# A change to a kernel

A Trainium2 kernel in Tile. Each change is traced through the code before it is run; then its result is given, and at the end why.

## The inputs

From the reference program:

~~~python
kernel_name = 'mk_conv_seq_d1_conv_nchw512_10f044'
def setup_inputs(seed: int = 0):
    np.random.seed(seed)
    _w = jnp.asarray
    def _rec_inputs():
        import jax
        import jax.numpy as jnp
        _gk = jax.random.key(seed)
        x = 7.22e-05 + 1 * jax.random.normal(jax.random.fold_in(_gk, 1), (16, 512, 32, 32), jnp.float32)
        return x
    x = _rec_inputs()
    def _L0_conv_setup():
        import jax, jax.numpy as jnp
        import numpy as np
        NUM_HEADS = 4
        NUM_GROUPS = 8
        EPS = 1e-05
        key = jax.random.key(seed)
        ks = jax.random.split(key, 4)
        b, c, h, w = (16, 512, 32, 32)
        x = jax.random.normal(ks[0], (b, c, h, w), dtype=jnp.float32)
        norm_gamma = jnp.ones((c,), dtype=jnp.float32)
        norm_beta = jnp.zeros((c,), dtype=jnp.float32)
        qkv_w = jax.random.normal(ks[1], (3 * c, c), dtype=jnp.float32) * c ** (-0.5)
        qkv_b = jnp.zeros((3 * c,), dtype=jnp.float32)
        proj_w = jax.random.normal(ks[2], (c, c), dtype=jnp.float32) * c ** (-0.5)
        proj_b = jnp.zeros((c,), dtype=jnp.float32)
        return {'x': x, 'norm_gamma': norm_gamma, 'norm_beta': norm_beta, 'qkv_w': qkv_w, 'qkv_b': qkv_b, 'proj_w': proj_w, 'proj_b': proj_b}
    _L0_conv_all = _L0_conv_setup()
    _L0_conv_in = {k: v for k, v in _L0_conv_all.items() if k in ('norm_gamma', 'norm_beta', 'qkv_w', 'qkv_b', 'proj_w', 'proj_b', )}
    del _L0_conv_all
    return {
        "x": x,
        "L0_conv_norm_gamma": _L0_conv_in["norm_gamma"],
        "L0_conv_norm_beta": _L0_conv_in["norm_beta"],
        "L0_conv_qkv_w": _L0_conv_in["qkv_w"],
        "L0_conv_qkv_b": _L0_conv_in["qkv_b"],
        "L0_conv_proj_w": _L0_conv_in["proj_w"],
        "L0_conv_proj_b": _L0_conv_in["proj_b"],
    }
~~~

## The kernel

This version passes the check below. Parts that the changes do not touch are left out, as marked.

~~~python
import math
from contextlib import ExitStack
import concourse.bass as bass
import concourse.tile as tile
from concourse import mybir
from concourse.bass import ds, ts
from concourse.masks import make_identity
from concourse._compat import with_exitstack
F32 = mybir.dt.float32
I32 = mybir.dt.int32
AF = mybir.ActivationFunctionType
ALU = mybir.AluOpType
AX = mybir.AxisListType
P = 128
HEADS = 4
GROUPS = 8
EPS = 1e-5
BLK = 32
# ... lines 19 to 25 stand in the diff
        nc = self.nc
        st = self.gn.tile([P, self.n // HALF, 6], F32, tag="st", name="st")
        for h in range(self.n // HALF):
            nc.vector.bn_stats(st[:, h, :], x[:, ts(h, HALF)])
        nc.vector.bn_aggr(mv[:, c, :], st.rearrange("p h s -> p (h s)"))
    def group(self, mv):
# ... lines 32 to 38 stand in the diff
        d = gn.tile([P, k], F32, tag="d", name="d")
        nc.vector.tensor_sub(d, mean, mu)
        d2 = gn.tile([P, k], F32, tag="d2", name="d2")
# ... lines 42 to 51 stand in the diff
        nc.vector.tensor_mul(sc, rstd, self.gamma)
        return mu, sc
    def apply(self, xn, x, mu, sc, c, on_scalar):
        nc, beta = self.nc, self.beta[:, c : c + 1]
        nc.vector.tensor_scalar(
            xn, x, mu[:, c : c + 1], sc[:, c : c + 1], ALU.subtract, ALU.mult
        )
        if on_scalar:
            nc.scalar.activation(xn, xn, AF.Identity, bias=beta)
        else:
            nc.vector.tensor_scalar(xn, xn, beta, None, ALU.add)
@with_exitstack
def attention_block(
    ctx: ExitStack,
    tc: tile.TileContext,
    x: bass.AP,
    gamma: bass.AP,
    beta: bass.AP,
    qkv_wT: bass.AP,
    qk_b: bass.AP,
    v_b: bass.AP,
    proj_wT: bass.AP,
    proj_b: bass.AP,
    out: bass.AP,
):
    nc = tc.nc
    B, C, N = x.shape
    NCC = C // P
    NH2 = N // HALF
    NB = N // P
    GC = C // GROUPS
    SCALE = 1.0 / math.sqrt(C // HEADS)
    assert C // HEADS == P and P % GC == 0 and GC % 32 == 0 and NCC == 4 and NH2 == 2
    dims = (B, C, N, NCC, NH2, NB, GC, SCALE)
    const = ctx.enter_context(tc.tile_pool(name="const", bufs=1))
    avg = const.tile([P, P], F32, name="avg")
    neghalf = const.tile([P, NCC], F32, name="neghalf")
    gamma_sb = const.tile([P, NCC], F32, name="gamma_sb")
    beta_sb = const.tile([P, NCC], F32, name="beta_sb")
    qkb_sb = const.tile([P, 2 * NCC], F32, name="qkb_sb")
    vb_sb = const.tile([P, NCC], F32, name="vb_sb")
    projb_sb = const.tile([P, NCC], F32, name="projb_sb")
    flag = const.tile([1, 1], I32, name="flag")
    consts = (avg, neghalf, gamma_sb, beta_sb, qkb_sb, vb_sb, projb_sb)
    sources = (gamma, beta, qkv_wT, qk_b, v_b, proj_wT, proj_b)
    with ExitStack() as fast:
        fast_path(fast, tc, x, sources, out, consts, flag, dims)
    redo = nc.values_load(flag[0:1, 0:1], min_val=0, max_val=1,
                          skip_runtime_bounds_check_because="a comparison's result: 0 or 1")
    with tc.If(redo > 0):
        with ExitStack() as general:
            general_path(general, tc, x, sources, out, consts, dims)
FACTORS = {
# ... lines 105 to 149 stand in the diff
            xs[b, c] = xpool.tile([P, N], F32, tag="x", name=f"x_{b}_{c}")
# ... lines 151 to 195 stand in the diff
            for r in range(2) for h in range(2)
        }
        b["t1"] = b["b12"]
        for n in ("t2", "t3", "t4"):
            b[n] = [
                tpool.tile([P, HALF], F32, tag=f"{prefix}{n}{k}", name=f"{prefix}{n}{k}")
# ... lines 202 to 335 stand in the diff
    def scores(s):
        b, h, j = where(s)
        sc = ps_s.tile([P, N], F32, tag="s", name=f"s_{s}")
        for half in range(NH2):
            nc.tensor.matmul(
                sc[:, ts(half, HALF)], ks[b, h][:, ts(j, P)], qs[b, h][:, ts(half, HALF)],
                start=True, stop=True,
            )
        ps[s] = ppool.tile([P, N], F32, tag="p", name=f"p_{s}")
        nc.scalar.activation(ps[s], sc, AF.Exp, scale=SCALE)
        if j == 1:
            tot[b, h] = lpool.tile([P, N], F32, tag="tot", name=f"tot_{b}_{h}")
            nc.vector.tensor_add(tot[b, h], ps[s - 1], ps[s])
        elif j > 1:
            nc.vector.tensor_add(tot[b, h], tot[b, h], ps[s])
    def denominators(b, h):
        t = tot.pop((b, h))
        tt = lpool.tile([P, N // BLK, BLK], F32, tag="tt", name=f"tt_{b}_{h}")
        nc.vector.transpose(tt.rearrange("p c m -> p (c m)"), t)
        part = lpool.tile([P, N // BLK], F32, tag="part", name=f"part_{b}_{h}")
        nc.vector.tensor_reduce(part, tt, AX.X, ALU.add)
        l = lpool.tile([BLK, 4, BLK], F32, tag="l", name=f"l_{b}_{h}")
        nc.vector.tensor_add(l[:, 0, :], part[ts(0, BLK), :], part[ts(1, BLK), :])
        nc.vector.tensor_add(l[:, 1, :], part[ts(2, BLK), :], part[ts(3, BLK), :])
        nc.vector.tensor_add(l[:, 2, :], l[:, 0, :], l[:, 1, :])
        nc.vector.transpose(l[:, 3, :], l[:, 2, :])
        r = lpool.tile([BLK, BLK], F32, tag="r", bufs=2, name=f"r_{b}_{h}")
        nc.vector.reciprocal(r, l[:, 3, :])
        row = dpool.tile([1, N], F32, tag="row", name=f"row_{b}_{h}")
        nc.sync.dma_start(row.rearrange("o (c i) -> (o c) i", i=BLK), r)
        rinv[b, h] = lpool.tile([P, N], F32, tag="rinv", name=f"rinv_{b}_{h}")
        nc.sync.dma_start(rinv[b, h], row.to_broadcast((P, N)))
        worst = lpool.tile([BLK, BLK], F32, tag="worst", name=f"worst_{b}_{h}")
        i = b * HEADS + h
        nc.vector.scalar_tensor_tensor(
            worst, l[:, 3, :], 1.0, r, ALU.mult, ALU.max, accum_out=spans[:, i : i + 1]
        )
    def weighted_sum(s):
        b, h, j = where(s)
        p = ps.pop(s)
        if j == 0:
            po[b, h] = ps_o.tile([P, N], F32, tag="o", name=f"po_{b}_{h}")
        for half in range(NH2):
            nc.tensor.matmul(
                po[b, h][:, ts(half, HALF)], vs[b, h // 2][:, h % 2, j, :], p[:, ts(half, HALF)],
                start=(j == 0), stop=(j == NB - 1),
# ... lines 382 to 442 stand in the diff
        if s < steps:
            b, h, j = where(s)
            if j == 0:
                plan = plan_head(b, h)
# ... lines 447 to 454 stand in the diff
            weighted_sum(s - 1)
    total = gn.tile([BLK, 1], F32, tag="total", name="total")
    nc.vector.tensor_reduce(total, spans, AX.X, ALU.add)
    most = ps_s.tile([P, N], F32, tag="s", name="most")
    nc.tensor.matmul(most[:1, :1], total, ones, start=True, stop=True)
# ... lines 460 to 469 stand in the diff
    qkv_wT, proj_wT = sources[2], sources[5]
    avg, neghalf, gamma_sb, beta_sb, qkb_sb, vb_sb, projb_sb = consts
    pool = ctx.enter_context(tc.tile_pool(name="g_one", bufs=1))
    work = ctx.enter_context(tc.tile_pool(name="g_two", bufs=2))
    ps_s = ctx.enter_context(tc.tile_pool(name="g_ps_s", bufs=2, space=bass.MemoryType.PSUM))
    ps_t = ctx.enter_context(tc.tile_pool(name="g_ps_t", bufs=2, space=bass.MemoryType.PSUM))
    ps_a = ctx.enter_context(tc.tile_pool(name="g_ps_a", bufs=2, space=bass.MemoryType.PSUM))
    ident = pool.tile([P, P], F32, name="ident")
    make_identity(nc, ident)
    wqkv = [pool.tile([P, 3 * C], F32, name=f"gw_{c}") for c in range(NCC)]
    wproj = [pool.tile([P, C], F32, name=f"gwp_{c}") for c in range(NCC)]
    for c in range(NCC):
        nc.sync.dma_start(wqkv[c], qkv_wT[ts(c, P), :])
        nc.sync.dma_start(wproj[c], proj_wT[ts(c, P), :])
    norm = Norm(nc, work, ps_a, avg, neghalf, gamma_sb, beta_sb, NCC, N)
    def product(lhs, rhs):
        acc = ps_a.tile([P, HALF], F32, tag="acc", name="g_acc")
        for c in range(NCC):
            nc.tensor.matmul(acc, lhs(c), rhs(c), start=(c == 0), stop=(c == NCC - 1))
        return acc
    with tc.For_i(0, B, 1) as b:
        xs = [pool.tile([P, N], F32, name=f"gx_{c}") for c in range(NCC)]
        xn = [pool.tile([P, N], F32, name=f"gxn_{c}") for c in range(NCC)]
        vs = [pool.tile([P, C], F32, name=f"gv_{j}") for j in range(NB)]
        q = [pool.tile([P, N], F32, name=f"gq_{w}") for w in range(2)]
        o = [pool.tile([P, N], F32, name=f"go_{h}") for h in range(HEADS)]
        mv = work.tile([P, NCC, 2], F32, tag="mv", name="g_mv")
        for c in range(NCC):
            nc.sync.dma_start(xs[c], x[ds(b, 1), ts(c, P), :].rearrange("b p n -> (b p) n"))
            norm.chunk(mv, xs[c], c)
        mu, sc = norm.group(mv)
        for c in range(NCC):
            norm.apply(xn[c], xs[c], mu, sc, c, False)
        for j in range(NB):
            acc = product(lambda c: xn[c][:, ts(j, P)], lambda c: wqkv[c][:, 2 * C : 3 * C])
            nc.scalar.copy(vs[j], acc)
        for h in range(HEADS):
            for w in range(2):
                i = w * HEADS + h
                for half in range(NH2):
                    acc = product(
                        lambda c: wqkv[c][:, ts(i, P)], lambda c: xn[c][:, ts(half, HALF)]
                    )
                    nc.scalar.activation(
                        q[w][:, ts(half, HALF)], acc, AF.Identity, bias=qkb_sb[:, i : i + 1]
                    )
            for qb in range(NB):
                s = ps_s.tile([P, N], F32, tag="s", name="g_s")
                for half in range(NH2):
                    nc.tensor.matmul(
                        s[:, ts(half, HALF)], q[0][:, ts(qb, P)], q[1][:, ts(half, HALF)],
                        start=True, stop=True,
                    )
                nmax = work.tile([P, 1], F32, tag="nmax", name="g_nmax")
                nc.vector.tensor_reduce(nmax, s, AX.X, ALU.max, negate=True)
                nc.vector.tensor_scalar_mul(nmax, nmax, SCALE)
                p = work.tile([P, N], F32, tag="p", name="g_p")
                l = work.tile([P, 1], F32, tag="l", name="g_l")
                nc.scalar.activation(p, s, AF.Exp, bias=nmax, scale=SCALE, accum_out=l)
                rinv = work.tile([P, 1], F32, tag="rinv", name="g_rinv")
                nc.vector.reciprocal(rinv, l)
                nc.vector.tensor_scalar_mul(p, p, rinv)
                pT = work.tile([P, NB, P], F32, tag="pT", name="g_pT")
                for g in range(NB // 4):
                    t = ps_t.tile([P, 4, P], F32, tag="t", name="g_t")
                    for i in range(4):
                        nc.tensor.transpose(t[:, i, :], p[:, ts(4 * g + i, P)], ident)
                    nc.vector.tensor_copy(pT[:, 4 * g : 4 * g + 4, :], t)
                acc = ps_a.tile([P, HALF], F32, tag="acc", name="g_po")
                for j in range(NB):
                    nc.tensor.matmul(
                        acc[:, :P], vs[j][:, ts(h, P)], pT[:, j, :],
                        start=(j == 0), stop=(j == NB - 1),
                    )
                nc.scalar.copy(o[h][:, ts(qb, P)], acc[:, :P])
        for i in range(NCC):
            for half in range(NH2):
                acc = product(lambda c: wproj[c][:, ts(i, P)], lambda c: o[c][:, ts(half, HALF)])
                y = work.tile([P, HALF], F32, tag="y", name="g_y")
                nc.vector.scalar_tensor_tensor(
                    y, acc, projb_sb[:, i : i + 1], xs[i][:, ts(half, HALF)], ALU.add, ALU.add
                )
                nc.sync.dma_start(
                    out[ds(b, 1), ts(i, P), ts(half, HALF)].rearrange("b p n -> (b p) n"), y
                )
def kernel(**inputs):
# ... lines 556 to 563 left out
    b, c, h, w = x.shape
    qkv_b = a("L0_conv_qkv_b")
    arrays = {
        "x": np.ascontiguousarray(x.reshape(b, c, h * w)),
        "gamma": columns(a("L0_conv_norm_gamma")),
        "beta": columns(a("L0_conv_norm_beta")),
        "qkv_wT": np.ascontiguousarray(a("L0_conv_qkv_w").T),
        "qk_b": columns(qkv_b[: 2 * c]),
        "v_b": columns(qkv_b[2 * c :]),
        "proj_wT": np.ascontiguousarray(a("L0_conv_proj_w").T),
        "proj_b": columns(a("L0_conv_proj_b")),
    }
    nc = bacc.Bacc("TRN2", target_bir_lowering=False, num_devices=1)
    args = [
        nc.dram_tensor(f"in_{n}", v.shape, mybir.dt.from_np(v.dtype), kind="ExternalInput").ap()
        for n, v in arrays.items()
    ]
    args.append(nc.dram_tensor("out_y", (b, c, h * w), F32, kind="ExternalOutput").ap())
# ... lines 582 to 584 left out
    return r.results[0]["out_y"].reshape(b, c, h, w)
~~~

## The check

Each version is built for the chip and then run in the instruction-level simulator with its race detector on. The run must end, and the outputs must be finite and agree with the reference within bounds. A version can fail by a data race, a semaphore race, a deadlock, NaN or inf, wrong values, a read of memory that it has not written, or a refusal by the build. The simulator fills memory that was never written with NaN and refuses most reads of bytes that still belong to an earlier tile. Tile gives a tile its slot at its first write; tiles of one tag take their slots in the order in which the code first writes them, while other ready work may be reordered; a deadlock over slots is found when the kernel is built.

## Change 1, to the kernel above

~~~diff
--- before.py
+++ after.py
@@ -19,7 +19,8 @@
 HALF = 512
 LIMIT = 1e20
 class Norm:
-    def __init__(self, nc, gn, ps, avg, neghalf, gamma, beta, ncc, n):
+    def __init__(self, nc, gn, ps, avg, neghalf, gamma, beta, ncc, n, tag="acc"):
+        self.tag = tag
         self.nc, self.gn, self.ps, self.avg, self.neghalf = nc, gn, ps, avg, neghalf
         self.gamma, self.beta, self.ncc, self.n = gamma, beta, ncc, n
     def chunk(self, mv, x, c):
@@ -32,7 +33,7 @@
         nc, gn, k = self.nc, self.gn, self.ncc
         mean = gn.tile([P, k], F32, tag="mean", name="mean")
         nc.vector.tensor_copy(mean, mv[:, :, 0])
-        pm = self.ps.tile([P, HALF], F32, tag="acc", name="pm")
+        pm = self.ps.tile([P, HALF], F32, tag=self.tag, name="pm")
         nc.tensor.matmul(pm[:, :k], self.avg, mean, start=True, stop=True)
         mu = gn.tile([P, k], F32, tag="mu", name="mu")
         nc.vector.tensor_copy(mu, pm[:, :k])
@@ -42,10 +43,10 @@
         nc.vector.tensor_mul(d2, d, d)
         v = gn.tile([P, k], F32, tag="vv", name="vv")
         nc.vector.tensor_add(v, d2, mv[:, :, 1])
-        pv = self.ps.tile([P, HALF], F32, tag="acc", name="pv")
+        pv = self.ps.tile([P, HALF], F32, tag=self.tag, name="pv")
         nc.tensor.matmul(pv[:, :k], self.avg, v, start=True, stop=True)
         ve = gn.tile([P, k], F32, tag="ve", name="ve")
-        nc.vector.tensor_scalar_add(ve, pv[:, :k], EPS)
+        self.last = nc.vector.tensor_scalar_add(ve, pv[:, :k], EPS)
         rstd = gn.tile([P, k], F32, tag="rstd", name="rstd")
         nc.gpsimd.tensor_tensor(rstd, ve, self.neghalf, ALU.pow)
         sc = gn.tile([P, k], F32, tag="sc", name="sc")
@@ -105,45 +106,40 @@
     1: ("a11", "b11"), 2: ("a12", "b21"), 3: ("s4", "b22"), 4: ("a22", "t4"),
     5: ("s1", "t1"), 6: ("s2", "t2"), 7: ("s3", "t3"),
 }
+SLOTS = {"a11": 0, "a12": 1, "a21": 2, "s3": 2, "a22": 3, "s1": 4, "s2": 5, "s4": 6}
 KC = 2
-def sums_of_a(eng, a, cols):
-    for k in range(KC):
-        def at(n):
-            return a[n][k][:, cols]
-        eng.tensor_add(at("s1"), at("a21"), at("a22"))
-        eng.tensor_sub(at("s3"), at("a11"), at("a21"))
-        eng.tensor_sub(at("s2"), at("s1"), at("a11"))
-        eng.tensor_sub(at("s4"), at("a12"), at("s2"))
-def sums_of_b(eng, b):
-    for k in range(KC):
-        eng.tensor_sub(b["t3"][k], b["b22"][k], b["b12"][k])
-        eng.tensor_sub(b["t1"][k], b["b12"][k], b["b11"][k])
-        eng.tensor_sub(b["t2"][k], b["b22"][k], b["t1"][k])
-        eng.tensor_sub(b["t4"][k], b["b21"][k], b["t2"][k])
+Q = 256
+OUTER = ((1, 5), (2, 6), (7, 4), (3,))
+ORDER = (1, 2, 6, 5, 7, 4, 3)
 def fast_path(ctx, tc, x, sources, out, consts, flag, dims):
     nc = tc.nc
     B, C, N, NCC, NH2, NB, GC, SCALE = dims
     gamma, beta, qkv_wT, qk_b, v_b, proj_wT, proj_b = sources
     avg, neghalf, gamma_sb, beta_sb, qkb_sb, vb_sb, projb_sb = consts
     HC = C // 2
-    wpool = ctx.enter_context(tc.tile_pool(name="w", bufs=1))
+    PAIRS = HEADS // 2
+    DRAM, PSUM = bass.MemoryType.DRAM, bass.MemoryType.PSUM
+    one = ctx.enter_context(tc.tile_pool(name="one", bufs=1))
+    wpool = ctx.enter_context(tc.tile_pool(name="w", bufs=2))
     xpool = ctx.enter_context(tc.tile_pool(name="x", bufs=NCC))
     tpool = ctx.enter_context(tc.tile_pool(name="t", bufs=1))
-    qkpool = ctx.enter_context(tc.tile_pool(name="qk", bufs=2))
+    rpool = ctx.enter_context(tc.tile_pool(name="r", bufs=1))
+    qkpool = ctx.enter_context(tc.tile_pool(name="qk", bufs=4))
     vpool = ctx.enter_context(tc.tile_pool(name="v", bufs=3))
     opool = ctx.enter_context(tc.tile_pool(name="o", bufs=HEADS + 1))
     ppool = ctx.enter_context(tc.tile_pool(name="p", bufs=3))
     lpool = ctx.enter_context(tc.tile_pool(name="l", bufs=1))
-    upool = ctx.enter_context(tc.tile_pool(name="u", bufs=1))
+    upool = ctx.enter_context(tc.tile_pool(name="u", bufs=2))
     ypool = ctx.enter_context(tc.tile_pool(name="y", bufs=4))
     gn = ctx.enter_context(tc.tile_pool(name="gn", bufs=2))
-    dpool = ctx.enter_context(tc.tile_pool(name="rows", bufs=4, space=bass.MemoryType.DRAM))
-    ps_s = ctx.enter_context(tc.tile_pool(name="ps_s", bufs=2, space=bass.MemoryType.PSUM))
-    ps_o = ctx.enter_context(tc.tile_pool(name="ps_o", bufs=1, space=bass.MemoryType.PSUM))
-    ps_a = ctx.enter_context(tc.tile_pool(name="ps_a", bufs=2, space=bass.MemoryType.PSUM))
-    spans = wpool.tile([BLK, B * HEADS], F32, name="spans")
-    ones = wpool.tile([BLK, 1], F32, name="ones")
-    xs, xb, vs, qs, ks, os_ = {}, {}, {}, {}, {}, {}
+    dpool = ctx.enter_context(tc.tile_pool(name="rows", bufs=4, space=DRAM))
+    kept = ctx.enter_context(tc.tile_pool(name="kept", bufs=1, space=DRAM))
+    ps_s = ctx.enter_context(tc.tile_pool(name="ps_s", bufs=2, space=PSUM))
+    ps_o = ctx.enter_context(tc.tile_pool(name="ps_o", bufs=1, space=PSUM))
+    ps_a = ctx.enter_context(tc.tile_pool(name="ps_a", bufs=1, space=PSUM))
+    spans = one.tile([BLK, B * HEADS], F32, name="spans")
+    ones = one.tile([BLK, 1], F32, name="ones")
+    xs, xb, vs, qs, ks, os_, ob = {}, {}, {}, {}, {}, {}, {}
     mvs, scaled = {}, {}
     def load_x(b):
         for c in range(NCC):
@@ -151,45 +147,38 @@
             eng = (nc.sync, nc.scalar)[c % 2] if b == 0 else nc.sync
             eng.dma_start(xs[b, c], x[b, ts(c, P), :])
     load_x(0)
+    primer = one.tile([BLK, 1], F32, name="primer")
+    nc.vector.memset(ones, 1.0)
+    nc.scalar.activation(primer, ones, AF.Exp)
     nc.vector.memset(avg, 0.0)
     for g in range(P // GC):
         nc.vector.memset(avg[ts(g, GC), ts(g, GC)], 1.0 / GC)
     nc.vector.memset(neghalf, -0.5)
-    nc.vector.memset(ones, 1.0)
-    for t, src in ((gamma_sb, gamma), (beta_sb, beta), (qkb_sb, qk_b)):
+    for t, src in (
+        (gamma_sb, gamma), (beta_sb, beta), (qkb_sb, qk_b), (vb_sb, v_b), (projb_sb, proj_b)
+    ):
         nc.scalar.dma_start(t, src)
-    def w_tiles(name, cols, dma, blocks):
-        w = {}
-        for n in ("a11", "a12", "a21", "a22", "s1", "s2", "s4"):
-            w[n] = [wpool.tile([P, cols], F32, name=f"{name}_{n}_{k}") for k in range(KC)]
-        w["s3"] = w["a21"]
-        for n, src in blocks:
-            for k in range(KC):
-                dma.dma_start(w[n][k], src[ts(k, P), :])
-        return w
-    def blocks_of(first, second):
-        return [
-            ("a11", first[: C // 2, :]), ("a12", first[C // 2 :, :]),
-            ("a21", second[: C // 2, :]), ("a22", second[C // 2 :, :]),
-        ]
-    wqk = w_tiles("wqk", C, nc.sync, blocks_of(qkv_wT[:, 0:C], qkv_wT[:, C : 2 * C]))
-    wv = w_tiles(
-        "wv", HC, nc.scalar,
-        blocks_of(qkv_wT[:, 2 * C : 2 * C + HC], qkv_wT[:, 2 * C + HC : 3 * C]),
-    )
-    nc.scalar.dma_start(vb_sb, v_b)
-    nc.scalar.dma_start(projb_sb, proj_b)
-    wp = w_tiles("wp", HC, nc.scalar, blocks_of(proj_wT[:, 0:HC], proj_wT[:, HC:C]))
-    norm = Norm(nc, gn, ps_a, avg, neghalf, gamma_sb, beta_sb, NCC, N)
+    norm = Norm(nc, gn, ps_a, avg, neghalf, gamma_sb, beta_sb, NCC, N, "y")
     def stats_chunk(b, c):
         if c == 0:
             mvs[b] = gn.tile([P, NCC, 2], F32, tag="mv", name=f"mv_{b}")
         norm.chunk(mvs[b], xs[b, c], c)
     def stats_group(b):
-        scaled[b] = norm.group(mvs.pop(b))
+        mu, sc = norm.group(mvs.pop(b))
+        nmu = None
+        if b > 0:
+            nmu = gn.tile([P, NCC], F32, tag="nmu", name=f"nmu_{b}")
+            nc.vector.tensor_scalar_mul(nmu, mu, -1.0)
+        scaled[b] = mu, sc, nmu
     def normalise(b, c, half=None):
         t = xs[b, c] if half is None else xs[b, c][:, ts(half, HALF)]
-        norm.apply(t, t, *scaled[b], c, True)
+        mu, sc, nmu = scaled[b]
+        if nmu is None:
+            norm.apply(t, t, mu, sc, c, True)
+        else:
+            i = slice(c, c + 1)
+            nc.scalar.activation(t, t, AF.Identity, bias=nmu[:, i])
+            nc.scalar.activation(t, t, AF.Identity, bias=beta_sb[:, i], scale=sc[:, i])
     def halves(tiles, prefix):
         b = {
             f"b{r + 1}{h + 1}": [tiles[2 * r + k][:, ts(h, HALF)] for k in range(KC)]
@@ -202,134 +191,297 @@
                 for k in range(KC)
             ]
         return b
+    def sums_of_b(b, rows=(1, 2), chunks=range(KC)):
+        def sub(o, i, j):
+            for k in chunks:
+                nc.vector.tensor_sub(b[o][k], b[i][k], b[j][k])
+        if 1 in rows:
+            sub("t1", "b12", "b11")
+        if 2 in rows:
+            sub("t2", "b22", "t1")
+            sub("t3", "t2", "b11")
+            sub("t4", "b21", "t2")
     def x_sums(b):
         xb[b] = halves([xs[b, c] for c in range(NCC)], "x")
-        sums_of_b(nc.vector, xb[b])
-    def quad(name, mm, results, shape=None):
-        banks = {}
-        def bank(i):
-            banks[i] = ps_a.tile([P, HALF], F32, tag="acc", name=f"{name}_{i}")
-            return banks[i]
+        sums_of_b(xb[b])
+    def o_blocks(b):
+        ob[b] = halves([os_[b, h] for h in range(HEADS)], "o")
+    def raw_blocks(site):
+        if site == "proj":
+            first, second = proj_wT[:, 0:HC], proj_wT[:, HC:C]
+        else:
+            first = qkv_wT[:, site * Q : (site + 1) * Q]
+            second = qkv_wT[:, C + site * Q : C + (site + 1) * Q]
+        return {
+            "a11": first[: C // 2, :], "a12": first[C // 2 :, :],
+            "a21": second[: C // 2, :], "a22": second[C // 2 :, :],
+        }
+    def load_block(dst, src):
+        to = dst.rearrange("p (r k) d -> p r k d", k=KC)
+        for k in range(KC):
+            nc.sync.dma_start(
+                to[:, :, k, :], src[ts(k, P), :].rearrange("p (r d) -> p r d", d=P)
+            )
+    stage, store = {}, {}
+    for site in (*range(PAIRS), "proj"):
+        for g, group in enumerate(OUTER):
+            store[site, g] = kept.tile(
+                [P, len(group), 7, P], F32, name=f"kept_{site}_{g}"
+            )
+    store["v"] = kept.tile([P, 7, KC, HC], F32, name="kept_v")
+    def stage_blocks(site):
+        raw = raw_blocks(site)
+        st = stage[site] = {}
+        names = ("a11", "a12", "a21", "a22", "s1", "s2")
+        if site == "proj":
+            for n in names[:4]:
+                st[n] = ypool.tile([P, HALF], F32, tag="y", name=f"st_{n}")
+            for i, n in enumerate(names[4:]):
+                st[n] = tpool.tile([P, HALF], F32, tag=f"ot2{i}", name=f"st_{n}")
+        else:
+            for i in range(3):
+                t = opool.tile([P, N], F32, tag="o", name=f"st_{site}_{i}")
+                for h in range(2):
+                    st[names[2 * i + h]] = t[:, ts(h, HALF)]
+        for n in names[:4]:
+            load_block(st[n].rearrange("p (s d) -> p s d", d=P), raw[n])
+    def stage_sums(site):
+        st = stage[site]
+        nc.vector.tensor_add(st["s1"], st["a21"], st["a22"])
+        nc.vector.tensor_sub(st["s2"], st["s1"], st["a11"])
+    def group_weights(site, g, first):
+        group = OUTER[g]
+        w = wpool.tile([P, 2, 7, P], F32, tag="w", name=f"w_{site}_{g}")
+        if not first:
+            nc.sync.dma_start(w[:, : len(group)], store[site, g])
+            return w
+        st, raw = stage[site], raw_blocks(site)
+        for i, p in enumerate(group):
+            n = FACTORS[p][0]
+            flat = w[:, i, 0:4, :].rearrange("p s d -> p (s d)")
+            if n in raw:
+                load_block(w[:, i, 0:4, :], raw[n])
+            elif n == "s1":
+                nc.vector.tensor_add(flat, st["a21"], st["a22"])
+            elif n == "s2":
+                nc.vector.tensor_sub(flat, st["s1"], st["a11"])
+            elif n == "s3":
+                nc.vector.tensor_sub(flat, st["a11"], st["a21"])
+            else:
+                nc.vector.tensor_sub(flat, st["a12"], st["s2"])
+        def at(n):
+            return w[:, : len(group), SLOTS[n], :]
+        nc.vector.tensor_add(at("s1"), at("a21"), at("a22"))
+        nc.vector.tensor_sub(at("s3"), at("a11"), at("a21"))
+        nc.vector.tensor_sub(at("s2"), at("s1"), at("a11"))
+        nc.vector.tensor_sub(at("s4"), at("a12"), at("s2"))
+        nc.sync.dma_start(store[site, g], w[:, : len(group)])
+        return w
+    wv = {}
+    def stage_v():
+        for i, n in enumerate(("a11", "a12", "a21", "a22", "s1", "s2", "s4")):
+            if i < 4:
+                t = ypool.tile([P, HALF], F32, tag="y", name=f"wv_{n}")
+            else:
+                t = tpool.tile([P, HALF], F32, tag=f"ot{2 + i % 2}{i // 6}", name=f"wv_{n}")
+            wv[n] = t.rearrange("p (k m) -> p k m", m=HC)
+        wv["s3"] = wv["a21"]
+        base = 2 * C
+        for n in ("a11", "a12", "a21", "a22"):
+            r, kk = int(n[1]) - 1, int(n[2]) - 1
+            for k in range(KC):
+                nc.sync.dma_start(
+                    wv[n][:, k, :], qkv_wT[ts(KC * kk + k, P), ds(base + r * HC, HC)]
+                )
+    def v_sums():
+        nc.vector.tensor_add(wv["s1"], wv["a21"], wv["a22"])
+        nc.vector.tensor_sub(wv["s2"], wv["s1"], wv["a11"])
+        nc.vector.tensor_sub(wv["s3"], wv["a11"], wv["a21"])
+        nc.vector.tensor_sub(wv["s4"], wv["a12"], wv["s2"])
+        for i, p in enumerate(ORDER):
+            nc.sync.dma_start(store["v"][:, i], wv[FACTORS[p][0]])
+    def strassen(name, mm, out_, spare=False):
+        t = {}
+        def bank(which):
+            if spare:
+                if "both" not in t:
+                    t["both"] = ps_s.tile([P, N], F32, tag="s", name=f"{name}_spare")
+                return t["both"][:, ts("xy".index(which), HALF)]
+            return ps_a.tile([P, HALF], F32, tag=which, name=f"{name}_{which}")
+        def kept_copy(n):
+            t[n] = upool.tile(
+                [P, HALF], F32, tag=n, bufs=1 if n == "u3" else 2, name=f"{name}_{n}"
+            )
+            nc.scalar.copy(t[n], t["x"])
         def p1():
-            mm(bank(1), 1, True)
-            u["p1"] = upool.tile([P, HALF], F32, tag="p1", name=f"{name}_p1")
-            nc.scalar.copy(u["p1"], banks[1])
+            t["x"] = bank("x")
+            mm(t["x"], 1, True)
+            kept_copy("p1")
+        def p2():
+            t["y"] = bank("y")
+            mm(t["y"], 2, True)
+            out_("c11", t["y"], t["p1"])
         def p6():
-            mm(bank(6), 6, True)
-            u[2] = upool.tile([P, HALF], F32, tag="u2", bufs=2, name=f"{name}_u2")
-            nc.vector.tensor_add(u[2], banks[6], u["p1"])
-        def p2():
-            mm(banks[1], 2, False)
-            results["c11"](banks[1])
+            mm(t["x"], 6, False)
+            kept_copy("u2")
+        def p5():
+            t["y"] = bank("y")
+            mm(t["y"], 5, True)
         def p7():
-            mm(bank(7), 7, True)
-            u[3] = upool.tile([P, HALF], F32, tag="u3", name=f"{name}_u3")
-            nc.vector.tensor_add(u[3], banks[7], u[2])
-        def p5():
-            mm(bank(5), 5, True)
-            results["c22"](banks[5], u[3])
+            mm(t["x"], 7, False)
+            kept_copy("u3")
+            out_("c22", t["y"], t["u3"])
         def p4():
-            mm(banks[7], 4, False)
-            results["c21"](banks[7], u[2])
+            mm(t["x"], 4, False)
+            out_("c21", t["x"])
         def p3():
-            mm(banks[5], 3, False)
-            results["c12"](banks[5], u[2])
-        u = {}
-        return [p1, p6, p2, p7, p5, p4, p3]
-    def qk_units(b, h):
+            mm(t["y"], 3, False)
+            out_("c12", t["y"], t["u2"])
+        units = {1: p1, 2: p2, 3: p3, 4: p4, 5: p5, 6: p6, 7: p7}
+        return [units[i] for i in ORDER]
+    def two_levels(name, site, b, blocks, finish, spare=(), room=None, r3=None):
+        R = {}
+        def part(g, i, row=None):
+            t = R[g][:, i]
+            return t if row is None else t[:, row, :]
+        def group_units(g):
+            group = OUTER[g]
+            n = len(group)
+            have = {}
+            def prepare():
+                have["w"] = group_weights(site, g, b == 0)
+                if g == 3:
+                    R[g] = r3() if r3 else rpool.tile(
+                        [P, 2, 2, HALF], F32, tag="r0", name=f"{name}_r3"
+                    )
+                else:
+                    R[g] = rpool.tile([P, 2, 2, HALF], F32, tag=f"r{g}", name=f"{name}_r{g}")
+                sums = ("t1", "t2", "t3", "t4")
+                if g in spare:
+                    for m, t in zip(sums, room(f"{name}_{g}")):
+                        have[m] = t.rearrange("p (i q) -> p i q", q=Q)
+                else:
+                    for m in sums:
+                        have[m] = tpool.tile(
+                            [P, 2, Q], F32, tag=f"in_{m}", name=f"{name}_{g}_{m}"
+                        )
+                for i, p in enumerate(group):
+                    def put(o, a, c):
+                        nc.vector.tensor_sub(have[o][:, i, :], inner(i, a), inner(i, c))
+                    put("t1", "b12", "b11")
+                    put("t2", "b22", "t1")
+                    put("t3", "t2", "b11")
+                    put("t4", "b21", "t2")
+            def inner(i, m):
+                if m[0] == "t":
+                    return have[m][:, i, :]
+                outer = blocks()[FACTORS[group[i]][1]]
+                return outer[int(m[1]) - 1][:, ts(int(m[2]) - 1, Q)]
+            def mm(acc, j, first):
+                an, bn = FACTORS[j]
+                for i in range(n):
+                    nc.tensor.matmul(
+                        acc[:, ts(i, Q)], have["w"][:, i, SLOTS[an], :], inner(i, bn),
+                        start=(first and i == 0), stop=True, skip_group_check=True,
+                    )
+            def out_(which, a, c=None):
+                row, half = int(which[1]) - 1, int(which[2]) - 1
+                dst = R[g][:, :n, row, ts(half, Q)]
+                def view(t):
+                    return t[:, : n * Q].rearrange("p (i q) -> p i q", q=Q)
+                if c is None:
+                    nc.scalar.copy(dst, view(a))
+                else:
+                    nc.vector.tensor_add(dst, view(a), view(c))
+            units = strassen(f"{name}_{g}", mm, out_, g in spare)
+            first = units[0]
+            units[0] = lambda: (prepare(), first())
+            last = units[-1]
+            units[-1] = lambda: (last(), combine(g))
+            return units
+        def combine(g):
+            if g == 1:
+                finish("c11", part(0, 0), part(1, 0))
+                nc.vector.tensor_add(part(1, 1), part(0, 0), part(1, 1))
+                nc.vector.tensor_add(part(1, 0), part(1, 1), part(0, 1))
+            elif g == 2:
+                nc.vector.tensor_add(part(2, 0), part(1, 1), part(2, 0))
+                finish("c21", part(2, 0), part(2, 1))
+                finish("c22", part(2, 0), part(0, 1))
+            elif g == 3:
+                finish("c12", part(1, 0), part(3, 0))
+        return [group_units(g) for g in range(len(OUTER))]
+    def qk_groups(b, pair, **kw):
+        def finish(which, a, c):
+            of, half = int(which[1]) - 1, int(which[2]) - 1
+            st = (qs, ks)[of]
+            for r in range(2):
+                h = 2 * pair + r
+                if (b, h) not in st:
+                    st[b, h] = qkpool.tile([P, N], F32, tag=f"qk{of}", name=f"qk{of}_{b}_{h}")
+                i = of * HEADS + h
+                nc.vector.scalar_tensor_tensor(
+                    st[b, h][:, ts(half, HALF)], a[:, r, :], qkb_sb[:, i : i + 1], c[:, r, :],
+                    ALU.add, ALU.add,
+                )
+        return two_levels(f"qk_{b}_{pair}", pair, b, lambda: xb[b], finish, **kw)
+    def v_units(b, jj, spare=False):
+        w = {}
+        def weights(i):
+            if b == 0:
+                return wv[FACTORS[i][0]]
+            at = ORDER.index(i)
+            if at % 3 == 0:
+                n = min(3, 7 - at)
+                t = wpool.tile([P, 2 * 7 * P], F32, tag="w", name=f"w_v_{b}_{jj}_{at}")
+                t = t[:, : n * KC * HC].rearrange("p (i k m) -> p i k m", k=KC, m=HC)
+                nc.sync.dma_start(t, store["v"][:, at : at + n])
+                for j in range(n):
+                    w[ORDER[at + j]] = t[:, j]
+            return w[i]
         def mm(acc, i, first):
-            wn, xn = FACTORS[i]
-            for k in range(KC):
-                nc.tensor.matmul(
-                    acc, wqk[wn][k][:, ts(h, P)], xb[b][xn][k],
-                    start=(first and k == 0), stop=(k == KC - 1), skip_group_check=True,
-                )
-        def dst(which, half):
-            store = (qs, ks)[which]
-            if (b, h) not in store:
-                store[b, h] = qkpool.tile(
-                    [P, N], F32, tag=f"qk{which}", name=f"qk{which}_{b}_{h}"
-                )
-            return store[b, h][:, ts(half, HALF)]
-        def bias(which):
-            return qkb_sb[:, which * HEADS + h : which * HEADS + h + 1]
-        def plus(which, half):
-            return lambda acc, u: nc.vector.scalar_tensor_tensor(
-                dst(which, half), acc, bias(which), u, ALU.add, ALU.add
-            )
-        return quad(f"qk_{b}_{h}", mm, {
-            "c11": lambda acc: nc.scalar.activation(dst(0, 0), acc, AF.Identity, bias=bias(0)),
-            "c12": plus(0, 1), "c21": plus(1, 0), "c22": plus(1, 1),
-        })
-    def v_units(b, jj):
-        def mm(acc, i, first):
-            wn, xn = FACTORS[i]
+            wi, bn = weights(i), FACTORS[i][1]
             for g in range(2):
                 for k in range(KC):
                     nc.tensor.matmul(
-                        acc[:, ts(g, HC)], xb[b][xn][k][:, ts(2 * jj + g, P)], wv[wn][k],
+                        acc[:, ts(g, HC)], xb[b][bn][k][:, ts(2 * jj + g, P)], wi[:, k, :],
                         start=(first and g == 0 and k == 0), stop=(k == KC - 1),
                         skip_group_check=True,
                     )
-        def dst(pair, half):
+        def out_(which, a, c=None):
+            pair, half = int(which[1]) - 1, int(which[2]) - 1
             if (b, pair) not in vs:
                 vs[b, pair] = vpool.tile([P, 2, NB, P], F32, tag="v", name=f"v_{b}_{pair}")
             j = half * (NB // 2) + 2 * jj
-            return vs[b, pair][:, :, j : j + 2, :].rearrange("p h j d -> p j h d")
-        def view(t):
-            return t.rearrange("p (j h d) -> p j h d", j=2, h=2)
-        def plus(pair, half):
-            return lambda acc, u: nc.vector.tensor_add(dst(pair, half), view(acc), view(u))
-        return quad(f"v_{b}_{jj}", mm, {
-            "c11": lambda acc: nc.scalar.copy(dst(0, 0), view(acc)),
-            "c12": plus(0, 1), "c21": plus(1, 0), "c22": plus(1, 1),
-        })
-    ob = {}
-    def o_sums(b):
-        ob[b] = halves([os_[b, h] for h in range(HEADS)], "o")
-        sums_of_b(nc.vector, ob[b])
-    def proj_units(b, o):
-        def mm(acc, i, first):
-            wn, on = FACTORS[i]
-            for k in range(KC):
-                nc.tensor.matmul(
-                    acc, wp[wn][k][:, ts(o, P)], ob[b][on][k],
-                    start=(first and k == 0), stop=(k == KC - 1), skip_group_check=True,
+            dst = vs[b, pair][:, :, j : j + 2, :].rearrange("p h j d -> p j h d")
+            def view(t):
+                return t.rearrange("p (j h d) -> p j h d", j=2, h=2)
+            if c is None:
+                nc.scalar.copy(dst, view(a))
+            else:
+                nc.vector.tensor_add(dst, view(a), view(c))
+        return strassen(f"v_{b}_{jj}", mm, out_, spare)
+    def proj_groups(b, eng, **kw):
+        def finish(which, a, c):
+            of, half = int(which[1]) - 1, int(which[2]) - 1
+            for r in range(2):
+                o = 2 * of + r
+                t = ypool.tile([P, HALF], F32, tag="y", name=f"y_{b}_{o}_{half}")
+                dma = nc.sync.dma_start(t, x[b, ts(o, P), ts(half, HALF)])
+                tc.add_manual_dep(
+                    dma.ins, last_eviction[b].ins.name,
+                    mybir.DependencyInfo(
+                        mybir.DependencyClass.Sync, mybir.DependencyReason.DATA
+                    ),
+                    reason="residual",
                 )
-        res = {}
-        def load(which, half):
-            t = ypool.tile([P, HALF], F32, tag="y", name=f"y_{b}_{o}_{which}_{half}")
-            nc.sync.dma_start(t, x[b, ts(o + 2 * which, P), ts(half, HALF)])
-            res[which, half] = t
-        def store(which, half):
-            nc.sync.dma_start(
-                out[b, ts(o + 2 * which, P), ts(half, HALF)], res.pop((which, half))
-            )
-        def bias(which):
-            return projb_sb[:, o + 2 * which : o + 2 * which + 1]
-        def c11(acc):
-            nc.vector.scalar_tensor_tensor(
-                res[0, 0], acc, bias(0), res[0, 0], ALU.add, ALU.add
-            )
-            store(0, 0)
-        def plus(which, half):
-            def f(acc, u):
-                t = upool.tile([P, HALF], F32, tag="yu", bufs=2, name=f"yu_{b}_{o}_{which}_{half}")
-                nc.vector.scalar_tensor_tensor(t, acc, bias(which), u, ALU.add, ALU.add)
-                nc.gpsimd.tensor_add(res[which, half], res[which, half], t)
-                store(which, half)
-            return f
-        units = quad(f"pp_{b}_{o}", mm, {
-            "c11": c11, "c12": plus(0, 1), "c21": plus(1, 0), "c22": plus(1, 1),
-        })
-        first = units[0]
-        def with_loads():
-            for which in range(2):
-                for half in range(NH2):
-                    load(which, half)
-            first()
-        return [with_loads] + units[1:]
-    ps, tot, po, rinv = {}, {}, {}, {}
+                eng.tensor_add(c[:, r, :], c[:, r, :], t)
+                nc.vector.scalar_tensor_tensor(
+                    t, a[:, r, :], projb_sb[:, o : o + 1], c[:, r, :], ALU.add, ALU.add
+                )
+                nc.sync.dma_start(out[b, ts(o, P), ts(half, HALF)], t)
+        return two_levels(f"pp_{b}", "proj", b, lambda: ob[b], finish, **kw)
+    ps, tot, po, rinv, last_eviction = {}, {}, {}, {}, {}
     def where(s):
         bh, j = divmod(s, NB)
         return (*divmod(bh, HEADS), j)
@@ -382,61 +534,95 @@
             )
         if j == NB - 1:
             os_[b, h] = opool.tile([P, N], F32, tag="o", name=f"o_{b}_{h}")
-            nc.scalar.copy(os_[b, h], po.pop((b, h)))
+            last_eviction[b] = nc.scalar.copy(os_[b, h], po.pop((b, h)))
     def divide(b, h):
         nc.vector.tensor_mul(os_[b, h], os_[b, h], rinv.pop((b, h)))
     def spread(plan, units, first, last):
         for i, u in enumerate(units):
             plan[first + i * (last - first) // len(units)].append(u)
-    def plan_head(b, h):
-        plan = [[] for _ in range(NB)]
-        if h == 0:
-            spread(plan, qk_units(b, 1), 0, NB)
-            if b > 0:
-                plan[3].append(lambda: o_sums(b - 1))
-                spread(plan, proj_units(b - 1, 0), 4, NB)
-        elif h == 1:
-            if b > 0:
-                spread(plan, proj_units(b - 1, 1), 0, 4)
-            spread(plan, qk_units(b, 2), 0, NB)
-        elif h == 2:
-            spread(plan, qk_units(b, 3), 0, 4)
-            if b + 1 < B:
-                plan[4].append(lambda: load_x(b + 1))
-                spread(plan, [lambda c=c: stats_chunk(b + 1, c) for c in range(NCC)], 5, 8)
-                plan[7].append(lambda: stats_group(b + 1))
-        elif b + 1 < B:
-            spread(plan, [lambda c=c: normalise(b + 1, c) for c in range(NCC)], 0, 1)
-            plan[0].append(lambda: x_sums(b + 1))
-            spread(
-                plan, qk_units(b + 1, 0) + v_units(b + 1, 0) + v_units(b + 1, 1), 1, NB
-            )
-        return plan
-    for c in range(NCC):
-        stats_chunk(0, c)
-    stats_group(0)
-    for half in range(NH2):
+    def bias_of_v(o):
+        acc = ps_a.tile([P, HALF], F32, tag="y", name=f"pb_{o}")
+        half, r = divmod(o, 2)
         for c in range(NCC):
-            normalise(0, c, half)
-    x_sums(0)
-    sums_of_a(nc.vector, wqk, ts(0, P))
-    sums_of_a(nc.gpsimd, wv, slice(0, HC))
-    sums_of_a(nc.gpsimd, wqk, slice(P, C))
-    for o in range(NCC):
-        acc = ps_a.tile([P, HALF], F32, tag="acc", name=f"pb_{o}")
-        half, oo = divmod(o, 2)
-        for c in range(NCC):
-            block = wp[f"a{half + 1}{c // KC + 1}"][c % KC]
+            block = stage["proj"][f"a{half + 1}{c // KC + 1}"]
             nc.tensor.matmul(
-                acc[:, 0:1], block[:, ts(oo, P)], vb_sb[:, c : c + 1],
+                acc[:, 0:1], block[:, ts(r * KC + c % KC, P)], vb_sb[:, c : c + 1],
                 start=(c == 0), stop=(c == NCC - 1),
             )
         nc.vector.tensor_add(
             projb_sb[:, o : o + 1], projb_sb[:, o : o + 1], acc[:, 0:1]
         )
-    sums_of_a(nc.gpsimd, wp, slice(0, HC))
-    for u in qk_units(0, 0) + v_units(0, 0) + v_units(0, 1):
-        u()
+    def kept_projection():
+        stage_sums("proj")
+        for g in range(len(OUTER)):
+            group_weights("proj", g, True)
+    def plan_head(b, h):
+        plan = [[] for _ in range(NB)]
+        if h == 0:
+            spread(plan, sum(qk_groups(b, 1), []), 0, NB)
+            if b > 0:
+                plan[3].append(lambda: o_blocks(b - 1))
+                plan[3].append(lambda: sums_of_b(ob[b - 1]))
+        elif h == 1:
+            if b == 0:
+                plan[0].append(lambda: stage_blocks("proj"))
+                spread(plan, [lambda o=o: bias_of_v(o) for o in range(NCC)], 2, 6)
+                plan[6].append(kept_projection)
+            else:
+                spread(plan, sum(proj_groups(b - 1, nc.gpsimd), []), 0, NB)
+            if b + 1 < B:
+                plan[1].append(lambda: load_x(b + 1))
+                spread(plan, [lambda c=c: stats_chunk(b + 1, c) for c in range(NCC)], 3, 7)
+                plan[6].append(lambda: stats_group(b + 1))
+                plan[7] += [lambda c=c: normalise(b + 1, c) for c in range(NCC)]
+        elif b + 1 < B:
+            if h == 2:
+                plan[0].append(lambda: x_sums(b + 1))
+                spread(plan, v_units(b + 1, 0) + v_units(b + 1, 1), 1, NB)
+            else:
+                spread(plan, sum(qk_groups(b + 1, 0), []), 0, NB)
+        return plan
+    def warm(n, name):
+        acc = ps_s.tile([P, N], F32, tag="s", name=name)
+        for _ in range(n):
+            ins = nc.tensor.matmul(acc[:, :P], avg, avg, start=True, stop=True)
+            tc.keep_in_program_order(ins)
+    def staggered(lists, lag):
+        at = [(g * lag + i, g, u) for g, us in enumerate(lists) for i, u in enumerate(us)]
+        return [u for _, _, u in sorted(at, key=lambda t: t[:2])]
+    def r3(pool, tag):
+        def f():
+            t = pool.tile([P, N], F32, tag=tag, name=f"r3_{tag}")
+            return t.rearrange("p (i r q) -> p i r q", i=1, r=2)
+        return f
+    def room(pool, tag):
+        def f(name):
+            ts_ = [pool.tile([P, N], F32, tag=tag, name=f"{name}_room_{i}") for i in range(2)]
+            return [t[:, ts(h, HALF)] for t in ts_ for h in range(2)]
+        return f
+    def run(units):
+        for u in units:
+            u()
+    stage_v()
+    stage_blocks(0)
+    for c in range(NCC):
+        stats_chunk(0, c)
+    stats_group(0)
+    before_power = norm.last
+    warm(9, "warm")
+    for half in range(NH2):
+        for c in range(NCC):
+            normalise(0, c, half)
+    with tc.issue_after(before_power.ins):
+        v_sums()
+    x_sums(0)
+    run(staggered([v_units(0, 0), v_units(0, 1, spare=True)], 1))
+    stage_sums(0)
+    run(staggered(
+        qk_groups(0, 0, spare=(1, 3), room=room(opool, "o"), r3=r3(opool, "o")), 4
+    ))
+    stage_blocks(1)
+    stage_sums(1)
     steps = B * HEADS * NB
     plan = []
     for s in range(steps + 1):
@@ -447,8 +633,7 @@
             scores(s)
             if j == 2 and s > NB:
                 divide(*where(s - NB)[:2])
-            for u in plan[j]:
-                u()
+            run(plan[j])
         if s > 0:
             if s % NB == 0:
                 denominators(*where(s - 1)[:2])
@@ -460,10 +645,15 @@
     fine = gn.tile([1, 1], F32, tag="fine", name="fine")
     nc.vector.tensor_scalar(fine, most[:1, :1], LIMIT, None, ALU.is_le)
     nc.vector.tensor_scalar(flag, fine, -1.0, 1.0, ALU.mult, ALU.add)
-    divide(B - 1, HEADS - 1)
-    o_sums(B - 1)
-    for u in proj_units(B - 1, 0) + proj_units(B - 1, 1):
-        u()
+    last = B - 1
+    o_blocks(last)
+    groups = proj_groups(last, nc.vector, spare=(1, 3), room=room(qkpool, "qk1"), r3=r3(qkpool, "qk0"))
+    sums_of_b(ob[last], (1,))
+    run(groups[0])
+    sums_of_b(ob[last], (2,), (0,))
+    divide(last, HEADS - 1)
+    sums_of_b(ob[last], (2,), (1,))
+    run(staggered(groups[1:], 4))
 def general_path(ctx, tc, x, sources, out, consts, dims):
     nc = tc.nc
     B, C, N, NCC, NH2, NB, GC, SCALE = dims
~~~

### Trace

1. Hunks in order.
 - `Norm` takes a PSUM tag and records `self.last`.
 - `SLOTS`, `Q`, `OUTER` and `ORDER` are new, and the resident weight tiles go.
 - Pools change: `one`, `w` (2), `r`, `qk` (4), `u` (2), `kept` in DRAM, and `ps_a` with one buffer for each of the tags "x" and "y".
 - The normalise step has a ScalarE form for b > 0.
 - `sums_of_b` is reordered.
 - Weights are staged in borrowed "y", "o" and `ot..` slots and kept in DRAM.
 - `strassen` replaces `quad`, and `two_levels` nests it.
 - `finish` reloads x from DRAM, with a manual dependency.
 - The plan, the start-up and the tail are rearranged.

2. PSUM room. `ps_s` has 2 tiles of 4 KiB, so 4 banks. `ps_o` takes 2 banks, and `ps_a` one bank for "x" and one for "y". The total is 8 of 8. `most` reuses tag "s", and the general path opens its pools after the fast stack closes. Fits.

3. SBUF room, in bytes per partition.
 - w 14336, x 16384
 - t: 12 × 2048 + 4 × 2048 = 32768
 - r 24576, qk 32768, v 24576, o 20480, p 12288
 - l: 12288 + 1024 = 13312
 - u: 5 × 2048 = 10240
 - y 8192

 The sum is 209920. With 32-byte padding, const is about 736, `one` about 320 and gn about 896, giving 211872. 26-text

4. Inner algebra. `b["t1"] = b["b12"]` is an alias, so b12 is lost after t1. Is it read later? The new order is t1 = b12-b11, t2 = b22-t1, t3 = t2-b11 = b22-b12, t4 = b21-t2. None needs b12 again, and FACTORS has no b12. For the weights, `SLOTS` puts s3 on a21: s1 reads a21 first, then s3 overwrites it, and s2 and s4 do not need it. This closes.

5. Accumulation. In ORDER 1,2,6,5,7,4,3, x holds P1, then P1+P6 = u2, then u2+P7 = u3, then u3+P4 = c21. y holds P2 (c11 = P2+p1), then P5 afresh (c22 = P5+u3), then P5+P3 (c12 adds u2). `start=(first and i == 0)` clears the whole bank's bits; the i=1 columns then overwrite because their bits are clear, which matches the Trainium skill's PSUM page. Each VectorE add has one PSUM operand. Values agree where columns are written.

6. Outer combine. Group results are R0=(P1,P5), R1=(P2,P6), R2=(P7,P4), R3=(P3). c11 = P1+P2. part(1,1) becomes P1+P6 and part(1,0) becomes u2+P5. part(2,0) = u2+P7, so c21 and c22 follow. c12 = part(1,0)+P3. Correct.

7. Weight layout. `load_block` writes slot r*2+k from src[k*128+p, r*128+d]: a11 is (0,0), a12 (0,1), a21 (1,0), a22 (1,1). This matches `SLOTS`. For v, a kept load of at most 3 uses up to 3*512 = 1536 of 1792 columns, at positions 0, 3 and 6 of ORDER. Fine.

8. Slots of "o" (5). Stage 0 takes 3 and group 1's room takes 2. Group 3 prepares at staggered position 12. Group 1 ended at 10, and group 3's own weight subtraction is stage 0's last read, so three slots come free for its room and r3. Stage 1's third tile then waits for one of group 3's three slots. In steady state 4 old heads plus `os_[b,0]` make 5, and `os_[b,1]` is written after the projection. No cycle.

9. Tag "y" in PSUM, bufs=1. For b > 0 and h = 1, `plan[6]` holds units 21..24, which are group 3's p1, p2, p6, p5; then `stats_group` asks for pm in the same tag. p5's tile stays live until p3, unit 27 in `plan[7]`. Does p3 need anything of pm? Its chain is p7, p4, p3, on x, `u3`, R and w, none made from the statistics; `normalise` comes after those units. p3 can be scheduled while pm waits, so no cycle is visible.

10. x, qk and v slots. `load_x(b+1)` comes after the last x reader, `qk_groups(b,1)` at h=0. qk pair 0 for b+1 at h=3 takes the slots of finished heads 0 and 1. vs needs its fourth tile only after head 1's last weighted sum at h=2, j=0. These close by those plan positions.

11. Partial groups. `OUTER` ends in `(3,)`, so n = 1 there. The matmul loop is `for i in range(n)`, writing `acc[:, ts(i, Q)]`; at n = 1 only columns 0..255 are written. What reads the accumulator? `out_` is careful: `t[:, : n * Q]`. `kept_copy` is not: `nc.scalar.copy(t[n], t["x"])` reads all 512 columns, for "p1", "u2" and "u3".

12. Is anything else writing columns 256..511 of that tile? In the first run, group 3 is spare, so `both` is a fresh `ps_s` tile and x is its columns 0..511. Its first write is p1's matmul on 0..255; p6, p7 and p4 write the same columns. y is columns 512 and up. `start=True` clears bits in the whole bank, but the PSUM page says only bits are cleared and unwritten bytes keep old data. Those bytes were last written under an earlier "s" tile: group 1's strassen, the spare v pass or the warm tile, the last of which covers only 128 columns. Nothing gives columns 256..511 to the new tile before the ScalarE copy. The read takes bytes of an earlier tile.

13. Does the stale half reach an output? `view(c)` takes the first n*Q columns, so the result would be right in value. The check nevertheless refuses the read itself. The same copy recurs in every group 3, at steady state on tag "x" after group 2's tile and again in the tail.

14. Remaining places. The residual `dma_start` has a Sync dependency on that batch's last eviction, emitted earlier. The DRAM `kept` tiles are written at b = 0 and read at b ≥ 1 through tracked tiles. GpSimd's `tensor_add` has SBUF operands only. v passes write both 256-column halves, so their `kept_copy` is whole. The behaviour of `keep_in_program_order` and `issue_after` is not printed.

15. Weighing. Room is tight but fits, the algebra holds, and no slot cycle is seen. The one fault is certain on every schedule: group 3's first `kept_copy` reads 256 columns that its tile never wrote. The forecast is a refused read during start-up, in `qk_groups(0, 0)`, group 3, p1. The doubt is whether the cleared bank counts as owned, since the values are unused.

Verdict before the run: it reads memory that it has not written, or goes out of bounds (chance of passing: 24 in 100).

### Result

The version deadlocked.

~~~text
DeadlockException: Deadlock detected!
Tile ot21_1623 (needed by I-1631, InstTensorTensor from kernel.py::197) is waiting for a slot of tag 'ot21' (without tag= or offset=, a tile's tag is its name) of pool 't' (bufs=1); all of that tag's slots are held by st_s2_825.
Tile x_3_0_2916 (needed by I-2917, InstDMACopy from kernel.py::148) is waiting for a slot of tag 'x' of pool 'x' (bufs=4); all of that tag's slots are held by x_2_0_1834, x_2_1_1836, x_2_2_1838, x_2_3_1840.
Tile pp_0_1_y_1887 (needed by I-1888, InstMatmult from kernel.py::383) is waiting for a slot of tag 'y' of pool 'ps_a' (bufs=1); all of that tag's slots are held by pp_0_1_y_1879.
Tile pp_0_2_t1_1944 (needed by I-1948, InstTensorTensor from kernel.py::370) is waiting for a slot of tag 'in_t1' of pool 't' (bufs=1); all of that tag's slots are held by pp_0_1_t1_1862.
Tile y_0_3_0_2001 (needed by I-2002, InstDMACopy from kernel.py::470) is waiting for a slot of tag 'y' of pool 'y' (bufs=4); all of that tag's slots are held by st_a12_821, y_0_0_0_1909, y_0_1_0_1914, y_0_2_0_1996.
Tile w_proj_3_2028 (needed by I-2029, InstTensorTensor from kernel.py::271) is waiting for a slot of tag 'w' of pool 'w' (bufs=2); all of that tag's slots are held by w_proj_1_1852, w_proj_2_1934.
Tile pp_0_2_x_1956 (needed by I-1957, InstMatmult from kernel.py::383) is waiting for a slot of tag 'x' of pool 'ps_a' (bufs=1); all of that tag's slots are held by pp_0_1_x_1874.
Tile o_1_2_2368 (needed by I-2369, InstTensorCopy from kernel.py::537) is waiting for a slot of tag 'o' of pool 'o' (bufs=5); all of that tag's slots are held by o_0_1_1067, o_0_2_1279, o_0_3_1536, o_1_0_1814, o_1_1_2156.
Tile po_1_3_2388 (needed by I-2389, InstMatmult from kernel.py::531) is waiting for a slot of tag 'o' of pool 'ps_o' (bufs=1); all of that tag's slots are held by po_1_2_2181.
[cut]
~~~

## Trying a fix

`w_proj_3_2028` is written by a TensorTensor, so its weights are being computed, not loaded. `prepare` passes `b == 0`, and `proj_groups(b - 1, ...)` passes 0 when batch 1 runs, although `kept_projection` already filled `store`. Group 3, factor s4, therefore reads `st_a12_821` and `st_s2_825` again. `st_s2_825` holds 'ot21', which `sums_of_b` needs for `ot21_1623`; the later projection groups need that sum, and `w_proj_3_2028` waits behind `w_proj_1_1852` and `w_proj_2_1934`. That closes the ring; the other printed waits appear to hang on it, though the list is cut. The projection must always load; moving the staged tiles would need more room. Steps 11 to 13 found a separate fault, which this patch mends as well: `kept_copy` reads 512 columns where group 3 writes 256.

~~~diff
--- before.py
+++ after.py
@@ -301,5 +301,5 @@
         for i, p in enumerate(ORDER):
             nc.sync.dma_start(store["v"][:, i], wv[FACTORS[p][0]])
-    def strassen(name, mm, out_, spare=False):
+    def strassen(name, mm, out_, spare=False, cols=HALF):
         t = {}
         def bank(which):
@@ -313,5 +313,5 @@
                 [P, HALF], F32, tag=n, bufs=1 if n == "u3" else 2, name=f"{name}_{n}"
             )
-            nc.scalar.copy(t[n], t["x"])
+            nc.scalar.copy(t[n][:, :cols], t["x"][:, :cols])
         def p1():
             t["x"] = bank("x")
@@ -350,5 +350,5 @@
             have = {}
             def prepare():
-                have["w"] = group_weights(site, g, b == 0)
+                have["w"] = group_weights(site, g, b == 0 and site != "proj")
                 if g == 3:
                     R[g] = r3() if r3 else rpool.tile(
@@ -394,5 +394,5 @@
                 else:
                     nc.vector.tensor_add(dst, view(a), view(c))
-            units = strassen(f"{name}_{g}", mm, out_, g in spare)
+            units = strassen(f"{name}_{g}", mm, out_, g in spare, n * Q)
             first = units[0]
             units[0] = lambda: (prepare(), first())
~~~

The last readers of the staged projection tiles become those of batch 0, so 'ot20', 'ot21' and the four 'y' slots come free before batch 1 sums its heads. All four groups are in `store` by then. Copies of n * Q columns match what the matmuls write and `view` reads; v keeps 512. No tile is added. The remaining risk is another slot cycle in the staggered tail or a race in the manual dependency. Chance of passing: 73 in 100.

The patched version passed the check.

The run confirms that the two mends together pass; the patched version was not run on a chip. The edit of the `group_weights` call is the one that cures the slot cycle: by the code the projection's weights are no longer built twice, and the stored ones are loaded. The heads that are summed while the kernel is in batch 1, h = 0, are those of batch 0 (`sums_of_b(ob[b - 1])`), not batch 1's own as the try put it. Nothing of the change is given up. The flag could also be handed down from `proj_groups` through `two_levels`. The `group_weights` edit was not tested alone, with the full-width `kept_copy` kept, so the run does not show that the full-width read would be refused.

## Why change 1 failed

The deciding rule: a slot stays held until its tile's last access is done, and a deadlock over slots is found at build. A staging tile may therefore borrow a slot of a tag only if no reader of it waits, directly or through other slots, for a tenant that needs the slot it holds. Before the change `wp` had slots of its own, and its sums were formed once, so no later tile waited for them.

On a chip. The build stops while the instructions are being ordered, so no program exists and nothing reaches a chip.

The trace in hindsight. Step 14 took the `kept` tiles as written at b = 0 and read at b ≥ 1. For the projection, `two_levels(f"pp_{b}", "proj", b, ...)` receives the kernel's `b - 1`, so the two batches are not the same number. The trace did not look for readers of the staging tiles after `kept_projection`. Setting `group_weights(site, g, b == 0)` beside `proj_groups(b - 1, nc.gpsimd)` shows the late read of `st["s2"]`, whose tag `f"ot2{i}"` is the one that the t2 of the o side needs.

Step 8 tested the SBUF tag "o"; no step tested `ot20`, `ot21` or the SBUF tag "y" against their staged tenants. Step 15's "no slot cycle is seen" therefore fell, and so did its "The one fault" and its forecast of a refused read: the slot cycle was a second fault, and it stopped the build first.

The full-width `kept_copy` of steps 11 to 13 is real by the code. Its refusal was never run: the first build stopped earlier, and the patched version copies `n * Q` columns. The byte sum in step 3 recounts correctly.

To carry over. When a change lends slots of one tag to staging tiles, find their last access across every call, with the argument each call really passes (here batch `b - 1`), and check that no tenant that needs one of those slots is needed before that access can run.
